# A change to a kernel

A Trainium2 kernel in raw Bass. Each change is traced through the code before it is run; then its result is given, and at the end why.

## The inputs

The reference program's inputs, by name, type and shape:

~~~text
x: float32 [3125, 256]
src: int32 [50000]
dst: int32 [50000]
edge_attr_128: float32 [50000, 128]
edge_attr_16: float32 [50000, 16]
edge_attr_64: float32 [50000, 64]
edge_weight1: float32 [50000, 1]
L0_gnn_W_in2f: float32 [256, 256]
L0_gnn_Wf1: float32 [64, 256]
L0_gnn_bf1: float32 [256]
L0_gnn_Wf2: float32 [256, 256]
L0_gnn_bf2: float32 [256]
L0_gnn_Wo1: float32 [256, 256]
L0_gnn_bo1: float32 [256]
L0_gnn_Wo2: float32 [256, 256]
L0_gnn_bo2: float32 [256]
L0_ffn_router_w: float32 [8, 256]
L0_ffn_w1: float32 [8, 256, 256]
L0_ffn_b1: float32 [8, 256]
L0_ffn_w2: float32 [8, 256, 256]
L0_ffn_b2: float32 [8, 256]
L1_gnn_W_l: float32 [256, 256]
L1_gnn_b_l: float32 [256]
L1_gnn_W_r: float32 [256, 256]
L1_gnn_b_r: float32 [256]
L1_gnn_W_e: float32 [16, 256]
L1_gnn_att: float32 [4, 64]
L1_gnn_W_res: float32 [256, 256]
L1_gnn_bias: float32 [256]
L1_ffn_Wg: float32 [256, 8]
L1_ffn_bg: float32 [8]
L1_ffn_W1: float32 [8, 256, 1024]
L1_ffn_b1: float32 [8, 1024]
L1_ffn_W2: float32 [8, 1024, 256]
L1_ffn_b2: float32 [8, 256]
L2_gnn_W1: float32 [256, 128]
L2_gnn_b1: float32 [128]
L2_gnn_W2: float32 [128, 64]
L2_gnn_b2: float32 [64]
L2_gnn_W3: float32 [64, 128]
L2_gnn_b3: float32 [128]
L2_gnn_W4: float32 [128, 256]
L2_gnn_b4: float32 [256]
L2_ffn_Wr: float32 [256, 8]
L2_ffn_br: float32 [8]
L2_ffn_W1: float32 [8, 256, 256]
L2_ffn_b1: float32 [8, 256]
L2_ffn_g1: float32 [8, 256]
L2_ffn_be1: float32 [8, 256]
L2_ffn_m1: float32 [8, 256]
L2_ffn_v1: float32 [8, 256]
L2_ffn_W2: float32 [8, 256, 256]
L2_ffn_b2: float32 [8, 256]
L2_ffn_g2: float32 [8, 256]
L2_ffn_be2: float32 [8, 256]
L2_ffn_m2: float32 [8, 256]
L2_ffn_v2: float32 [8, 256]
L2_ffn_Wo: float32 [8, 256, 256]
L2_ffn_bo: float32 [8, 256]
L3_gnn_Wn: float32 [256, 256]
L3_gnn_bn: float32 [256]
L3_gnn_We: float32 [256, 128]
L3_gnn_be: float32 [256]
L3_gnn_attn: float32 [1, 1, 256]
L3_ffn_gate_w: float32 [256, 8]
L3_ffn_gate_b: float32 [8]
L3_ffn_w1: float32 [8, 256, 1024]
L3_ffn_b1: float32 [8, 1024]
L3_ffn_w2: float32 [8, 1024, 256]
L3_ffn_b2: float32 [8, 256]
~~~

## The kernel

This version passes the check below. Parts that the changes do not touch are left out, as marked.

~~~python
from contextlib import ExitStack
import numpy as np
import concourse.bass as bass
from concourse import mybir
F32 = mybir.dt.float32
I32 = mybir.dt.int32
BF16 = mybir.dt.bfloat16
FP16 = mybir.dt.float16
U16 = mybir.dt.uint16
ALU = mybir.AluOpType
ACT = mybir.ActivationFunctionType
AX = mybir.AxisListType
P = 128
N = 3125
D = 256
DC = D // P
E = 50000
NT = -(-N // P)
NP = NT * P
TAIL = N - (NT - 1) * P
EC = E // P
EX = E - EC * P
PAIR = 2 * P
BATCH = 4
TWO = BATCH // 2
RING = 5
NB = -(-(E // PAIR + NT) // (TWO * RING)) * RING
# ... lines 28 to 35 left out
META = 4
SPAN = 512
# ... lines 38 to 40 left out
ITEMS = PAIRS + NT * (SPANS - 1)
UN = 5
NI = NT // UN
assert NT % UN == 0
def at(tensor, t, width):
    if isinstance(t, int):
        return tensor[:, t * width:(t + 1) * width]
    return tensor[:, bass.ds(t * width, width)]
class Placement:
    def __init__(self, nc, s, key, other, fields, weighted):
        self.key, self.other, self.fields, self.weighted = key, other, fields, weighted
        self.first = {}
        at_column = 0
        for name, width in fields:
# ... lines 55 to 57 left out
        self.width = at_column + META
        self.pos = self.meta = None
# ... lines 60 to 80 left out
    def sb(self, name, shape, dt=F32):
        return self.ctx.enter_context(self.nc.sbuf_tensor(f"{self.name}_{name}", shape, dt))
# ... lines 83 to 87 left out
class Net:
    def __init__(self, nc, arrays, ctx):
# ... lines 90 to 94 left out
        self.before = s.sb("before", [P, P])
# ... lines 96 to 98 left out
        self.columns = s.sb("columns", [P, P])
# ... lines 100 to 106 left out
        self.by_dst = Placement(nc, s, "dst", "src", (("edge_attr_128", 128), ("edge_attr_16", 16)), False)
# ... lines 108 to 111 left out
        self.counts = nc.dram_tensor("counts", [(ITEMS + P) * P, SPAN], U16, kind="Internal").ap()
# ... lines 113 to 116 left out
    def table(self, width):
        if width not in self.tables:
            self.tables[width] = self.nc.dram_tensor(f"table{width}", [NP, width], F32, kind="Internal").ap()
# ... lines 120 to 128 left out
def tiled(ap, width):
    return ap.rearrange("p (t d) -> p t d", d=width)
# ... lines 131 to 140 left out
        self.xn = s.sb("xn", [P, UN * D])
        self.xT = s.sb("xT", [P, UN * D])
# ... lines 143 to 148 left out
        self.normed = s.sem("normed")
# ... lines 150 to 184 left out
    def turn(self, pe, net, q, k, width=D, tick=None):
# ... lines 186 to 193 left out
    def keep(self, act, q, k, rows=P, chunks=DC):
# ... lines 195 to 199 left out
    def project(self, pe, q, k, out, weights, last=True):
# ... lines 201 to 204 left out
def setup(net):
# ... lines 206 to 244 left out
class Numbering:
    def __init__(self, s, shared, to, near, far, weight):
        self.to, self.near, self.far, self.weight = to, near, far, weight
# ... lines 248 to 273 left out
    def vector(self, dve, net):
        to, near, far = self.to, self.near, self.far
# ... lines 276 to 298 left out
        link(dve.tensor_copy(t["ahead"], t["ps"][:, 0, 0:NT]))
        link(dve.tensor_copy(t["count"], t["ps"][:, 1, 0:NT]))
        base, pairs, first = t["base"], t["pairs"], t["first"]
# ... lines 302 to 307 left out
        link(dve.scalar_tensor_tensor(base, first, float(PAIR), t["ahead"], ALU.mult, ALU.add))
        link(dve.tensor_scalar(base, base, -1.0, None, ALU.add))
        pos = (t["pos_a"], t["pos_b"])
# ... lines 311 to 345 left out
class CellNumbering:
    COLUMNS = 13
    GROUPS = EC // COLUMNS
# ... lines 349 to 352 left out
        self.to, self.near, self.far, self.weight, self.t = to, near, far, weight, shared
        assert self.COLUMNS * self.GROUPS == EC and self.OF_PART * self.COLUMNS == self.ROWS <= P and self.OF_PART % 2 == 0
        wide, cells, blocks = [P, EC + 1], [P, CELLS], [P, NT]
        self.key = s.sb("cell_key", wide)
# ... lines 357 to 361 left out
        self.before = s.sb("cell_before", [P, P], BF16)
# ... lines 363 to 385 left out
        self.first = s.sb("cell_first", blocks)
# ... lines 387 to 398 left out
        self.taken = s.sem("cell_taken")
# ... lines 400 to 417 left out
    def vector(self, dve, net):
        t, to, near, far = self.t, self.to, self.near, self.far
        key, a_i, b_i = self.key, t["part"], self.part_b
# ... lines 421 to 518 left out
    def tensor(self, pe, net):
        pe.sem_inc(self.hot_free, 2)
        pe.sem_inc(self.taken, 2)
# ... lines 522 to 550 left out
        for j in range(EC):
            g, c = divmod(j, self.COLUMNS)
            i, row = divmod(j, self.ROWS)
            if c == 0:
                pe.wait_ge(self.hot_ready, g + self.GROUPS + 2)
            out = self.ps[:, (g % 2 * self.COLUMNS + c) % 2, 0:CELLS]
            own = self.ident[0:self.ROWS, row:row + 1].to_broadcast([self.ROWS, P])
            pe.wait_ge(self.taken, j + 1)
            pe.matmul(out, self.before[:, :], self.hot[g % 2][:, c * KEYS:c * KEYS + CELLS], start=True, stop=False)
            pe.matmul(out, own, at(self.upto_high, i, CELLS), start=False, stop=False)
# ... lines 561 to 572 stand in the diff
        self.tick = s.sem(f"scatter_tick_{to.key}")
# ... lines 574 to 590 stand in the diff
        if self.placed is not None:
# ... lines 592 to 607 stand in the diff
                c = self.to.first[name]
                if j < EC:
                    rows = tiled(self.a[name][0:EC * P, :].rearrange("(p j) w -> p (j w)", p=P)[:, j * w:(j + w_j) * w], w)
                else:
                    rows = self.a[name][EC * P:E, :].unsqueeze(1)
                sp.dma_start(rec[:, :, c:c + w], rows).then_inc(self.left_loaded, 16)
    def scatter_left(self, pool):
        to = self.to
        pool.wait_ge(self.left_loaded, 16 * len(to.fields) * len(self.left))
        if self.placed is not None:
            pool.wait_ge(self.placed, self.chunks + 1)
        pool.sem_inc(self.tick, 1)
        for n, (j, w_j, p) in enumerate(self.left):
            pool.tensor_copy(tiled(self.rec[n][0:p, 0:w_j * to.width], to.width)[:, :, to.number:to.width],
                             to.meta[0:p, j * META:(j + w_j) * META].rearrange("p (j r) -> p j r", r=META))\
                .then_inc(self.left_copied, 1)
        pool.wait_ge(self.left_copied, len(self.left))
        for n, (j, w_j, p) in enumerate(self.left):
            for c in range(w_j):
# ... lines 627 to 633 stand in the diff
            to.pos = s.sb(f"pos_{to.key}", [P, EC + 1], I32)
            to.meta = s.sb(f"meta_{to.key}", [P, (EC + 1) * META])
            to.blanked = s.sem(f"blanked_{to.key}")
# ... lines 637 to 642 stand in the diff
def l0_gnn_nodes(net):
    nc, a = net.nc, net.a
    table = net.table(D)
    JC = 13
    CHUNKS = EC // JC
    DEEP = 3
    assert CHUNKS % DEEP == 0
    with ExitStack() as ctx:
# ... lines 651 to 657 left out
        by_dst = Numbering(s, shared, net.by_dst, dst, src, None)
        scatter = Scatter(s, net, net.by_src, JC, DEEP, CHUNKS, placed=by_src.pos_ready)
# ... lines 660 to 672 left out
        def _(sp):
            for name, into in (("src", src), ("dst", dst), ("edge_weight1", weight)):
                flat = a[name] if name != "edge_weight1" else a[name].rearrange("e o -> (e o)")
                sp.dma_start(into[:, 0:EC], flat[0:EC * P].rearrange("(p j) -> p j", p=P)).then_inc(ids_loaded, 16)
                sp.dma_start(into[0:EX, EC:EC + 1], flat[EC * P:E].rearrange("(p j) -> p j", j=1)).then_inc(ids_loaded, 16)
            sp.dma_start(wv, chunked(a["L0_gnn_W_in2f"])).then_inc(w_loaded, 16)
            sp.wait_ge(blank_step, 4)
            for to in (net.by_src, net.by_dst):
                sp.dma_start(to.records.rearrange("(p n t) r -> p n (t r)", p=P, t=BLANKS),
                             blank[to.key][:, :].unsqueeze(1).to_broadcast([P, ST // BLANKS, BLANKS * to.width])).then_inc(to.blanked, 16)
# ... lines 683 to 689 left out
            sp.wait_ge(net.by_dst.blanked, 16)
# ... lines 691 to 755 left out
class Gather:
    def __init__(self, s, net, placed, table, width, lo):
        self.net, self.placed, self.table, self.width, self.lo, self.n = net, placed, table, width, lo, placed.width - lo
        self.rec = [s.sb(f"rec{b}", [P, BATCH * self.n]) for b in range(RING)]
        self.idx = [s.sb(f"idx{b}", [P, BATCH], I32) for b in range(RING)]
        self.rows = [s.sb(f"rows{b}", [P, BATCH * width]) for b in range(RING)]
# ... lines 762 to 768 left out
        self.pool_tick = s.sem("pool_tick")
# ... lines 770 to 774 left out
    def load(self, sp, more=None):
        with sp.Fori(0, NB // RING) as i:
            for b in range(RING):
                self.load_batch(sp, i * RING + b, b)
                if more is not None:
                    more(sp, i * RING + b, b)
    def gather_batch(self, pool, q, b):
        pool.wait_ge(self.hot_ready, q + 1)
        pool.wait_ge(self.rows_free, q + 1)
        pool.sem_inc(self.pool_tick, 1)
        for k in range(BATCH):
            pool.indirect_dma_start(at(self.rows[b], k, self.width), None, self.table,
                                    bass.IndirectOffsetOnAxis(self.idx[b][:, k:k + 1], 0)).then_inc(self.rows_loaded[b], 16)
# ... lines 788 to 796 left out
    def columns(self, b, k, c, w):
# ... lines 798 to 832 left out
def block_of(eng, placed, pair):
    return eng.value_load(placed.block_row[0:1, bass.ds(pair, 1)], min_val=0, max_val=NT - 1)
def open_sums(net, pe, ps, opens):
    width = ps.shape[1]
    for lo in range(0, width, 512):
# ... lines 838 to 844 stand in the diff
    WIDE = BATCH * P
# ... lines 846 to 852 stand in the diff
        bf1_low = s.sb("bf1_low", [P, HC])
        bf1_cols = s.sb("bf1_cols", [P, HC * P])
# ... lines 855 to 866 left out
        loaded = s.sem("loaded")
# ... lines 868 to 999 left out
        def _(act):
# ... lines 1001 to 1007 left out
            def power(q, i, b):
                for c in range(HC):
                    act.wait_ge(hidden, HC * q + c + 1)
                    act.wait_ge(hid_ready, HC * q + c + 1)
                    act.activation(raised[c][:, :], ps_h[:, c, :], ACT.Abs, bias=bf1[:, c:c + 1]).then_inc(sized, 1)
# ... lines 1013 to 1015 left out
                for c in range(HC):
                    act.wait_ge(powered, HC * q + c + 1)
                    act.activation(raised[c][:, :], raised[c][:, :], ACT.Ln, bias=half[:, :], scale=0.5).then_inc(logged, 1)
# ... lines 1019 to 1027 left out
THIRD = (0, 1, 2, 0, 1)
def third_free(q):
# ... lines 1030 to 1042 stand in the diff
        bo1_low = s.sb("bo1_low", [P, DC])
        bo1_cols = s.sb("bo1_cols", [P, DC * P])
# ... lines 1045 to 1050 left out
        loaded = s.sem("loaded")
# ... lines 1052 to 1062 left out
        def _(sp):
# ... lines 1064 to 1068 left out
            for q in range(CHUNKS):
                scatter.load(sp, q, q // DEEP, q % DEEP)
            scatter.load_left(sp)
        @block.gpsimd
        def _(pool):
# ... lines 1074 to 1080 stand in the diff
            dve.wait_ge(loaded, 80)
            link(dve.memset(half[:, :], 0.5))
# ... lines 1083 to 1130 left out
        def _(act):
# ... lines 1132 to 1134 left out
            def power(t, i, b):
# ... lines 1136 to 1143 left out
                act.activation(raised[b][:, :], raised[b][:, :], ACT.Ln, bias=half[:, :], scale=0.5).then_inc(logged, 1)
            skewed(act, (0, lambda t, i, b: f.keep(act, t, b)), (2, power), ring=UN, total=NT)
GROUP = UN * P
# ... lines 1147 to 1149 left out
def moe(net, name, router, bias, layers, last, last_bias):
    nc, a = net.nc, net.a
    with ExitStack() as ctx:
        s = net.scope(name, ctx)
        xT = s.sb("xT", [P, DC * NP])
        logits = s.sb("logits", [P, NT * EXPERTS])
        mix = s.sb("mix", [P, NT * EXPERTS])
        moe_front(net, name, logits, router, xT=xT)
# ... lines 1158 to 1164 stand in the diff
        s = net.scope(name + "f", ctx)
        f = Front(s)
        rows = s.sb("rows", [EXPERTS, D])
# ... lines 1168 to 1172 left out
        copied = s.sem("copied")
        kept = s.sem("kept")
        logits_ready = s.sem("logits_ready")
        pool_tick = s.sem("pool_tick")
# ... lines 1177 to 1191 stand in the diff
                    if xn is not None:
                        pool.wait_ge(f.normed, t + 1)
                        pool.sem_inc(pool_tick, 1)
                        pool.tensor_copy(at(xn, t, D), at(f.xn, k, D)).then_inc(copied, 1)
                        continue
                    pool.wait_ge(f.xT_ready, UN + t + 1)
                    pool.sem_inc(pool_tick, 1)
                    for c in range(DC):
                        ins = pool.tensor_copy(xT[:, bass.ds(c * NP + t * P, P)], f.lhsT(k, c))
                    ins.then_inc(copied, 1)
        @block.vector
        def _(dve):
# ... lines 1204 to 1213 left out
            def normalize(t, i, k):
                if xn is not None:
                    dve.wait_ge(copied, t + 1)
# ... lines 1217 to 1219 left out
            def keep(t, i, k):
                if keeps_tokens:
                    dve.wait_ge(f.normed, t + 1)
                    dve.tensor_tensor(at(net.x, t, D), at(net.x, t, D), at(f.xn, k, D), ALU.add).then_inc(kept, 1)
            def logit(t, i, k):
                dve.wait_ge(f.projected, UN + t + 1)
                dve.sem_inc(dve_tick, 1)
                dve.tensor_copy(at(logits, t, EXPERTS), ps[:, THIRD[k], 0:EXPERTS]).then_inc(logits_ready, 1)
# ... lines 1228 to 1243 left out
        def _(act):
            f.start_scalar(act)
            f.root(act, net)
            with act.Fori(0, NI) as i:
                for k in range(UN):
                    t = i * UN + k
                    if xT is not None:
                        act.wait_ge(copied, t + 1)
# ... lines 1252 to 1262 left out
def softmax_experts(dve, link, act_exp, vals, best, out, total):
    link(dve.tensor_reduce(best[:, :], by_expert(vals), AX.X, ALU.max))
    link(dve.tensor_tensor(by_expert(out), by_expert(vals), over_experts(best), ALU.subtract))
    act_exp()
# ... lines 1267 to 1273 stand in the diff
            s = net.scope(name + "c", ctx)
            lg = s.sb("lg", [P, NT * EXPERTS])
# ... lines 1276 to 1287 left out
            loaded = s.sem("loaded")
# ... lines 1289 to 1294 left out
            if to:
                ahead = s.sb("ahead", [P, NT * EXPERTS])
                either = s.sb("either", [P, NT * EXPERTS])
                start = s.sb("start", [P, EXPERTS])
                groups = s.sb("groups", [P, EXPERTS])
                groups_i = s.sb("groups_i", [P, EXPERTS], I32)
                slot = s.sb("slot", [P, NT])
                room = s.sb("room", [P, NT])
                group_no_i = s.sb("group_no_i", [P, to.groups], I32)
# ... lines 1304 to 1314 stand in the diff
                act.wait_ge(to_power, 1)
                act.activation(power[:, :], power[:, :], ACT.Exp).then_inc(powered, 1)
# ... lines 1317 to 1322 left out
                        .then_inc(counted, 1)
            @block.gpsimd
# ... lines 1325 to 1330 stand in the diff
                def act_exp():
                    dve.sem_inc(to_power, 1)
                    dve.wait_ge(powered, 1)
                if bias is None:
                    link(dve.tensor_copy(lg[:, :], logits[:, :]))
# ... lines 1336 to 1426 left out
def moe_bias(net, name, mix, bias, acc):
    nc = net.nc
    with ExitStack() as ctx:
        s = net.scope(name + "b", ctx)
        rows = s.sb("rows", [EXPERTS, D])
# ... lines 1432 to 1435 left out
        loaded = s.sem("loaded")
        taken = s.sem("taken")
# ... lines 1438 to 1481 left out
def moe_experts(net, name, xT, mix, acc, layers, last):
# ... lines 1483 to 1488 left out
    with ExitStack() as ctx:
# ... lines 1490 to 1517 left out
        def load(sp, e, b):
            for l, (w, _, _) in enumerate(layers):
                k, n = a[w].shape[1], a[w].shape[2]
                flat = a[w].rearrange("e k n -> (e k) n")[bass.ds(e * k, k), :]
                sp.dma_start(w_in[l][b][:, :].rearrange("p (c n) -> p c n", n=n), chunked(flat)).then_inc(w_loaded[b], 16)
            k = last.shape[1]
            flat = last.rearrange("e k n -> (e k) n")[bass.ds(e * k, k), :]
            sp.dma_start(tiled(w_out[b][:, :], D), chunked(flat)).then_inc(w_loaded[b], 16)
# ... lines 1526 to 1578 left out
        def _(act):
# ... lines 1580 to 1585 left out
            with act.Fori(0, EXPERTS // 2) as i:
                for b in range(2):
# ... lines 1588 to 1595 left out
                    with act.Fori(0, NI) as g:
                        q = e * NI + g
                        for l, (_, vs, func) in enumerate(layers):
# ... lines 1599 to 1601 left out
                            for c in range(halves[l]):
                                half, m = divmod(c, widths[l + 1])
                                act.wait_ge(products, q * H + starts[l] + c + 1)
                                act.activation(hT[l][:, m * GROUP + half * PART:m * GROUP + (half + 1) * PART],
                                               ps_h[:, c % 4, 0:PART], func,
                                               bias=own[l][0][:, m:m + 1],
# ... lines 1608 to 1610 left out
        def _(dve):
# ... lines 1612 to 1622 left out
            for l, (_, vs, _) in enumerate(layers):
                if len(vs) > 1:
                    bias, gain, shift, mean, var = (t[:, :] for t in vec[l])
# ... lines 1626 to 1640 left out
SLICE = 2 * P
class Counting:
    EACH = 12
    HOTS = 3
    HALF = PAIRS // 2
    def __init__(self, s, net, groups):
        self.net, self.placed, self.groups = net, net.by_src, groups
# ... lines 1648 to 1653 left out
        self.meta = net.work[0:self.HALF, 7 * self.run:7 * self.run + 2 * PAIR * 2]
# ... lines 1655 to 1779 left out
    def store(self, act, g, b, u):
        n = g * self.EACH + u
        act.wait_ge(self.total_ready, n + 2)
        act.dma_start(self.net.counts[bass.ds(n * P, P), :], self.total[b * self.EACH + u][:, :]).then_inc(self.total_stored[b], 16)
    def end_scalar(self, act):
        for n in range(2):
            act.wait_ge(self.total_stored[n], 16 * self.EACH * (self.groups // 2 + 1))
class Dispatch:
    def __init__(self, net, s, choices, groups, capacity):
        self.choices, self.groups, self.capacity = choices, groups, capacity
        self.slot_in = [s.sb(f"slot_in{c}", [P, NT], I32) for c in range(choices)]
        self.slot_out = [s.sb(f"slot_out{c}", [P, NT], I32) for c in range(choices)] if capacity else self.slot_in
        self.weight = [s.sb(f"weight{c}", [P, NT]) for c in range(choices)]
# ... lines 1793 to 1809 stand in the diff
    with ExitStack() as ctx:
        s = net.scope(name + "s", ctx)
        scattered = s.sem("scattered")
        if counting:
            ps = s.ps("ps", [P, 7, 512])
        block = ctx.enter_context(nc.Block())
        if counting:
# ... lines 1817 to 1826 left out
        def _(pool):
            if counting:
                counting.prepare_pool(pool)
            pool.wait_ge(net.tokens_cleared, 16)
            pool.sem_inc(net.tick, 1)
            for t in range(NT):
                rows = P if t < NT - 1 else TAIL
                for c in range(to.choices):
                    pool.indirect_dma_start(to.tokens, bass.IndirectOffsetOnAxis(to.slot_in[c][0:rows, t:t + 1], 0),
# ... lines 1836 to 1842 stand in the diff
    BANKS = FC // 2
    TILES = SLICE // P
    with ExitStack() as ctx:
# ... lines 1846 to 1848 left out
        rows = [s.sb(f"rows{b}", [P, TILES * D]) for b in range(2)]
        xT = [s.sb(f"xT{b}", [P, DC * SLICE]) for b in range(2)]
# ... lines 1851 to 1860 left out
        loaded = s.sem("loaded")
# ... lines 1862 to 1874 left out
        dve_tick = s.sem("dve_tick")
# ... lines 1876 to 1881 stand in the diff
            return eng.value_load(to.expert_row[0:1, bass.ds(g, 1)], min_val=0, max_val=EXPERTS - 1)
        def of_expert(w, e):
            return chunked(a[w].rearrange("e k n -> (e k) n")[bass.ds(e * a[w].shape[1], a[w].shape[1]), :])
        @block.sync
        def _(sp):
            sp.dma_start(b1_rows[:, :], a[b1].rearrange("e (c p) -> (e c) p", p=P)).then_inc(loaded, 16)
            sp.dma_start(b2_all[:, :], spread(a[b2].rearrange("e d -> (e d)"))).then_inc(loaded, 16)
            def load_in(g, i, b):
                e = expert_of(sp, g)
                sp.wait_ge(turned, g + 1)
                sp.dma_start(tiled(rows[b][:, :], D),
                             to.tokens[bass.ds(g * SLICE, SLICE), :].rearrange("(t p) d -> p t d", p=P)).then_inc(rows_loaded[b], 16)
                sp.wait_ge(hidden, (g + 1) * BANKS)
                sp.dma_start(w_in[b][:, :].rearrange("p (c n) -> p c n", c=DC), of_expert(w1, e)).then_inc(w_in_loaded[b], 16)
            def load_out(g, i, b):
                e = expert_of(sp, g)
# ... lines 1898 to 1903 stand in the diff
            pe.sem_inc(hidden, 2 * BANKS)
            pe.sem_inc(outs, 2 * TILES)
            if counting:
                counting.start_tensor(pe)
# ... lines 1908 to 1954 left out
            def last(g, i, b):
# ... lines 1956 to 1959 left out
        def _(act):
# ... lines 1961 to 1965 left out
            def activate(g, i, b):
                e = expert_of(act, g)
                act.wait_ge(outs, (g + 1) * TILES)
                for n in range(BANKS):
                    act.wait_ge(hidden, (g + 2) * BANKS + n + 1)
                    act.sem_inc(act_tick, 1)
                    for m in (2 * n, 2 * n + 1):
# ... lines 1973 to 1978 stand in the diff
                        counting.store(act, g, b, u)
            skewed(act, (0, activate), (1, store), **run)
            if counting:
                counting.end_scalar(act)
        @block.vector
        def _(dve):
# ... lines 1985 to 1989 left out
            def keep(g, i, b):
                dve.wait_ge(turned, g + 3)
                dve.wait_ge(hidden, (g + 1) * BANKS)
                dve.tensor_copy(xT[b][:, :], ps_t[:, :]).then_inc(xT_ready, 1)
# ... lines 1994 to 2021 left out
            def last(g, i, b):
                if isinstance(g, int) and g == to.groups - 1:
                    put_out(g, i, b, lambda t: None)
            if counting:
                counting.start_vector(dve)
            skewed(dve, (1, count_first), (0, keep), (1, finish), (2, last), **run)
# ... lines 2028 to 2033 stand in the diff
                               tiled(y[b][:, :], D)).then_inc(stored[b], 16)
                pool.wait_ge(stored[b], i * 16 + 16)
                pool.sem_inc(y_free, 1)
            pool.sem_inc(y_free, 2)
            skewed(pool, (0, store), **run)
def moe_combine(net, name, to):
    nc = net.nc
    LARGEST = float(np.finfo(np.float32).max)
    with ExitStack() as ctx:
        s = net.scope(name + "o", ctx)
        rows = [s.sb(f"rows{c}", [P, NT * D]) for c in range(to.choices)]
        fixed = s.sb("fixed", [P, 3])
        chain = s.sem("chain")
        gathered = [s.sem(f"gathered{i}") for i in range(NI)]
# ... lines 2048 to 2050 left out
        def _(pool):
            for t in range(NT):
                for c in range(to.choices):
                    pool.indirect_dma_start(at(rows[c], t, D), None, to.outputs,
                                            bass.IndirectOffsetOnAxis(to.slot_out[c][:, t:t + 1], 0)).then_inc(gathered[t // UN], 16)
        @block.vector
        def _(dve):
            if not to.capacity:
                for t in range(NT):
                    if t % UN == 0:
                        dve.wait_ge(gathered[t // UN], 16 * to.choices * UN)
                    for c in range(to.choices):
                        if c:
                            dve.wait_ge(step, t * (to.choices - 1) + c)
# ... lines 2065 to 2084 left out
CAPACITY = max(1, -(-5 * N // (4 * EXPERTS)))
ROOM = -(-CAPACITY // SLICE) * SLICE
# ... lines 2087 to 2093 stand in the diff
def l2_ffn(net):
    def names(n):
# ... lines 2096 to 2098 left out
def l3_ffn(net):
    moe_sparse(net, "l3f", net.a["L3_ffn_gate_w"], net.a["L3_ffn_gate_b"], "capacity", 1, EXPERTS * ROOM // SLICE,
               "L3_ffn_w1", "L3_ffn_b1", ACT.Relu, "L3_ffn_w2", "L3_ffn_b2")
ATTR_PRODUCTS = ((0, 0), (0, 1), (0, 2), (1, 0), (1, 1), (1, 2), (2, 0), (2, 1))
def edge_means(net):
# ... lines 2104 to 2108 left out
    with ExitStack() as ctx:
        s = net.scope("means", ctx)
        n = placed.width - lo
        rec = [s.sb(f"rec{b}", [P, BATCH * n]) for b in range(RING)]
# ... lines 2113 to 2122 left out
        loaded = [s.sem(f"loaded{b}") for b in range(RING)]
# ... lines 2124 to 2144 left out
        def _(sp):
            def load(q, i, b):
                sp.wait_ge(turned, q + 1)
                sp.dma_start(tiled(rec[b][:, :], n), batch_records(placed.records, q, lo, placed.width))\
                    .then_inc(loaded[b], 16)
            def keep(q, i, b):
                sp.wait_ge(kept, RING + q + 1)
                sp.dma_start(net.attr_parts[bass.ds(q * P, P), :], partsT[b][:, :]).then_inc(stored[b], 16)
# ... lines 2153 to 2175 left out
        def _(act):
            act.sem_inc(kept, RING)
            def first(q, i, b):
# ... lines 2179 to 2194 left out
        def _(dve):
# ... lines 2196 to 2205 left out
            def last(q, i, b):
# ... lines 2207 to 2220 left out
def gat_edges(net, name, heads, each, table, lo, logits_of, tops=None):
# ... lines 2222 to 2227 left out
    with ExitStack() as ctx:
# ... lines 2229 to 2265 left out
        logits = logits_of(s, g, ps_x, nodehot, logit, logit_ready, nodehot_ready)
# ... lines 2267 to 2432 left out
class L1Logits:
    SLOPE = 0.2
    def __init__(self, net, xr, att, s, g, ps_x, nodehot, logit, logit_ready, nodehot_ready):
        self.net, self.xr, self.att, self.g = net, xr, att, g
# ... lines 2437 to 2442 left out
        self.loaded = s.sem("we_loaded")
# ... lines 2444 to 2451 left out
        self.pool_tick = s.sem("e_pool_tick")
    def load(self, sp):
        sp.dma_start(self.we[:, :], self.net.a["L1_gnn_W_e"]).then_inc(self.loaded, 16)
        sp.wait_ge(self.split_step, 5)
        for n, (_, part) in enumerate(ATTR_PRODUCTS):
            sp.dma_start(self.we_parts[n * 16:(n + 1) * 16, :], self.we_part[part][:, :]).then_inc(self.parts_laid, 16)
# ... lines 2458 to 2520 left out
def l1_gnn(net):
# ... lines 2522 to 2535 left out
def l1_nodes(net, xr, res, att, own_logit):
# ... lines 2537 to 2540 left out
    with ExitStack() as ctx:
# ... lines 2542 to 2551 left out
        loaded = s.sem("loaded")
# ... lines 2553 to 2573 left out
        def _(dve):
# ... lines 2575 to 2580 left out
            def left(t, i, k):
# ... lines 2582 to 2586 left out
                dve.tensor_tensor(at(res, t, D), ps[:, THIRD[k], 512:512 + D], bs["bias"][:, :], ALU.add)
# ... lines 2588 to 2690 left out
def gcn_dense(net, hs):
    nc, a = net.nc, net.a
    WIDE = 10
    HALF = SPAN // 2
# ... lines 2695 to 2705 left out
    with ExitStack() as ctx:
        s = net.scope("l2d", ctx)
        counts = [s.sb(f"counts{b}", [P, SPAN], U16) for b in range(NT)]
# ... lines 2709 to 2715 left out
        bias = {n: s.sb(n, [P, 1]) for n in ("L2_gnn_b1", "L2_gnn_b2")}
# ... lines 2717 to 2720 left out
        loaded = s.sem("loaded")
# ... lines 2722 to 2733 left out
        taken = s.sem("taken")
# ... lines 2735 to 2843 left out
        def _(dve):
# ... lines 2845 to 2849 left out
            def scale(n):
# ... lines 2851 to 2857 left out
                for h in range(2 if halved(c, g) else 1):
                    own, first = slice(h * k_in, (h + 1) * k_in), g * SPAN + h * HALF
# ... lines 2860 to 2941 left out
        loaded = s.sem("loaded")
# ... lines 2943 to 2977 left out
def l2_gnn(net):
# ... lines 2979 to 2981 left out
class L3Logits:
    SLOPE = 0.01
    def __init__(self, net, wide, s, g, ps_x, nodehot, logit, logit_ready, nodehot_ready):
        self.net, self.wide, self.g, self.logit, self.logit_ready = net, wide, g, logit, logit_ready
# ... lines 2986 to 2989 left out
    def load(self, sp):
        pass
# ... lines 2992 to 3027 left out
def l3_gnn(net):
# ... lines 3029 to 3034 left out
def l3_nodes(net, wide):
# ... lines 3036 to 3038 left out
    with ExitStack() as ctx:
# ... lines 3040 to 3056 left out
        loaded = s.sem("loaded")
# ... lines 3058 to 3082 left out
        def _(dve):
# ... lines 3084 to 3097 left out
            def bias(t, i, k):
# ... lines 3099 to 3107 left out
            def finish(t, i, k):
                dve.wait_ge(dotted, t + 1)
                dve.tensor_scalar(h[:, bass.ds(t * W + D, 1)], dot[:, k:k + 1], const[:, :], None, ALU.add).then_inc(h_ready, 1)
# ... lines 3111 to 3138 left out
def l3_finish(net):
    nc = net.nc
    W = D + 1
    with ExitStack() as ctx:
# ... lines 3143 to 3147 left out
        acc = tiled(net.work[:, 0:NT * W], W)
        @block.vector
        def _(dve):
            link = Chain(dve, chain)
            link(dve.tensor_scalar(share[:, :], acc[:, :, D], 1e-16, None, ALU.add))
# ... lines 3153 to 3159 stand in the diff
        for stage in STAGES:
            stage(net)
# ... lines 3162 to 3175 left out
def kernel(**inputs):
# ... lines 3177 to 3180 left out
    for name, value in inputs.items():
        arrays[f"in_{name}"] = np.ascontiguousarray(value)
        aps[name] = nc.dram_tensor(f"in_{name}", value.shape, mybir.dt.from_np(arrays[f"in_{name}"].dtype),
                                   kind="ExternalInput").ap()
# ... lines 3185 to 3188 left out
~~~

## The check

Each version is built for the chip and then run in the instruction-level simulator with its race detector on. The run must end, and the outputs must be finite and agree with the reference within bounds. A version can fail by a data race, a semaphore race, a deadlock, NaN or inf, wrong values, a read of memory that it has not written, or a refusal by the build. The simulator fills memory that was never written with NaN and refuses most reads of bytes that still belong to an earlier tile.

## Change 1, to the kernel above

~~~diff
--- before.py
+++ after.py
@@ -561,12 +561,12 @@
             pe.matmul(out, own, at(self.upto_low, i, CELLS), start=False, stop=True).then_inc(self.run_ready, 1)
 class Scatter:
     def __init__(self, s, net, to, columns, ring, chunks, first=0, last=True, placed=None):
-        self.to, self.a, self.columns, self.ring, self.chunks = to, net.a, columns, ring, chunks
+        self.to, self.a, self.ring, self.chunks, self.first = to, net.a, ring, chunks, first
+        self.columns = (columns,) * ring if isinstance(columns, int) else columns
         self.placed = placed
-        assert first % columns == 0
-        self.ahead = first // columns
-        self.rec = [s.sb(f"rec_{to.key}{b}", [P, columns * to.width]) for b in range(ring)]
-        self.pos_at = [s.sb(f"pos_at_{to.key}{b}", [P, columns], I32) for b in range(ring)]
+        assert len(self.columns) == ring and chunks % ring == 0
+        self.rec = [s.sb(f"rec_{to.key}{b}", [P, self.columns[b] * to.width]) for b in range(ring)]
+        self.pos_at = [s.sb(f"pos_at_{to.key}{b}", [P, self.columns[b]], I32) for b in range(ring)]
         self.loaded = [s.sem(f"loaded_{to.key}{b}") for b in range(ring)]
         self.scattered = [s.sem(f"scattered_{to.key}{b}") for b in range(ring)]
         self.copied = s.sem(f"copied_{to.key}")
@@ -574,17 +574,22 @@
         self.left_loaded = s.sem(f"left_loaded_{to.key}")
         self.left_copied = s.sem(f"left_copied_{to.key}")
         self.left_scattered = s.sem(f"left_scattered_{to.key}")
-        done = first + chunks * columns
-        self.left = [(j, min(columns, EC - j), P) for j in range(done, EC, columns)] + [(EC, 1, EX)] if last else []
+        done = first + chunks // ring * sum(self.columns)
+        self.left = []
+        if last:
+            most = self.columns[0]
+            self.left = [(j, min(most, EC - j), P) for j in range(done, EC, most)] + [(EC, 1, EX)]
+    def taken(self, i, b, width):
+        start, n = (i * sum(self.columns) + sum(self.columns[0:b]) + self.first) * width, self.columns[b] * width
+        return slice(start, start + n) if isinstance(i, int) else bass.ds(start, n)
     def load(self, sp, q, i, b):
         if not isinstance(i, int) or i:
-            sp.wait_ge(self.scattered[b], i * 16 * self.columns)
+            sp.wait_ge(self.scattered[b], i * 16 * self.columns[b])
         rec = tiled(self.rec[b][:, :], self.to.width)
         for name, w in self.to.fields:
             c = self.to.first[name]
             rows = self.a[name][0:EC * P, :].rearrange("(p j) w -> p (j w)", p=P)
-            sp.dma_start(rec[:, :, c:c + w], tiled(rows[:, bass.ds((q + self.ahead) * (self.columns * w), self.columns * w)], w))\
-                .then_inc(self.loaded[b], 16)
+            sp.dma_start(rec[:, :, c:c + w], tiled(rows[:, self.taken(i, b, w)], w)).then_inc(self.loaded[b], 16)
     def scatter(self, pool, q, i, b):
         to = self.to
         pool.wait_ge(self.loaded[b], (i + 1) * 16 * len(to.fields))
@@ -592,16 +597,16 @@
             pool.wait_ge(self.placed, q + 1)
         pool.sem_inc(self.tick, 1)
         pool.tensor_copy(tiled(self.rec[b][:, :], to.width)[:, :, to.number:to.width],
-                         at(to.meta, q + self.ahead, self.columns * META).rearrange("p (j r) -> p j r", r=META)).then_inc(self.copied, 1)
-        pool.tensor_copy(self.pos_at[b][:, :], at(to.pos, q + self.ahead, self.columns)).then_inc(self.copied, 1)
+                         to.meta[:, self.taken(i, b, META)].rearrange("p (j r) -> p j r", r=META)).then_inc(self.copied, 1)
+        pool.tensor_copy(self.pos_at[b][:, :], to.pos[:, self.taken(i, b, 1)]).then_inc(self.copied, 1)
         pool.wait_ge(self.copied, 2 * q + 2)
         pool.sem_inc(self.tick, 1)
-        for j in range(self.columns):
+        for j in range(self.columns[b]):
             pool.indirect_dma_start(to.records, bass.IndirectOffsetOnAxis(self.pos_at[b][:, j:j + 1], 0),
                                     at(self.rec[b], j, to.width), None).then_inc(self.scattered[b], 16)
     def load_left(self, sp):
-        for b in range(self.ring):
-            sp.wait_ge(self.scattered[b], self.chunks // self.ring * 16 * self.columns)
+        for b in range(self.ring if self.chunks else 0):
+            sp.wait_ge(self.scattered[b], self.chunks // self.ring * 16 * self.columns[b])
         for n, (j, w_j, p) in enumerate(self.left):
             rec = tiled(self.rec[n][0:p, 0:w_j * self.to.width], self.to.width)
             for name, w in self.to.fields:
@@ -627,7 +632,7 @@
                 pool.indirect_dma_start(to.records, bass.IndirectOffsetOnAxis(to.pos[0:p, j + c:j + c + 1], 0),
                                         self.rec[n][0:p, c * to.width:(c + 1) * to.width], None).then_inc(self.left_scattered, 16)
         pool.wait_ge(self.left_scattered, 16 * sum(w_j for _, w_j, _ in self.left))
-def l0_gnn(net):
+def layer_0(net):
     with ExitStack() as ctx:
         s = net.scope("l0", ctx)
         for to in (net.by_src, net.by_dst):
@@ -637,6 +642,7 @@
         l0_gnn_nodes(net)
         l0_gnn_edges(net)
         l0_gnn_update(net)
+        l0_ffn(net)
 def batch_records(records, q, lo, hi):
     rows = records[bass.ds(q * (BATCH * P), BATCH * P), :]
     return rows.rearrange("(t p) r -> p t r", p=P)[:, :, lo:hi]
@@ -838,7 +844,17 @@
         n = min(512, width - lo)
         ins = pe.matmul(ps[:, lo:lo + n], net.zeros[:, 0:P], net.zeros[:, 0:n], start=opens, stop=not opens)
     return ins
-BESIDE = EC // NB * NB
+class Beside:
+    EDGES = (2, 1, 2, 1, 2)
+    UPDATE, UPDATES = 5, 15
+    FRONT = 7
+    GROUP, GROUPS = 3, 32
+    of_edges = NB // RING * sum(EDGES)
+    of_update = of_edges + UPDATE * UPDATES
+    of_front = of_update + FRONT * NI
+    of_groups = of_front + GROUP * GROUPS
+    LEFT = EC - of_groups
+    assert 0 < LEFT <= 12
 def l0_gnn_edges(net):
     nc, a = net.nc, net.a
     HC = D // P
@@ -846,7 +862,7 @@
     with ExitStack() as ctx:
         s = net.scope("l0e", ctx)
         g = Gather(s, net, net.by_src, net.table(D), D, 0)
-        scatter = Scatter(s, net, net.by_dst, BESIDE // NB, RING, NB, last=False)
+        scatter = Scatter(s, net, net.by_dst, Beside.EDGES, RING, NB, last=False)
         wf1 = s.sb("wf1", [64, D])
         wf2 = s.sb("wf2", [P, HC * D])
         bf1 = s.sb("bf1", [P, HC])
@@ -1030,13 +1046,12 @@
     return UN + q - 1
 def l0_gnn_update(net):
     nc, a = net.nc, net.a
-    JC = 10
     DEEP = 3
-    CHUNKS = (EC - BESIDE) // JC // DEEP * DEEP
+    CHUNKS = Beside.UPDATES
     with ExitStack() as ctx:
         s = net.scope("l0u", ctx)
         f = Front(s)
-        scatter = Scatter(s, net, net.by_dst, JC, DEEP, CHUNKS, first=BESIDE)
+        scatter = Scatter(s, net, net.by_dst, Beside.UPDATE, DEEP, CHUNKS, first=Beside.of_edges, last=False)
         wo1 = s.sb("wo1", [P, DC * D])
         wo2 = s.sb("wo2", [P, DC * D])
         bo1 = s.sb("bo1", [P, DC])
@@ -1074,7 +1089,6 @@
             with pool.Fori(0, CHUNKS // DEEP) as i:
                 for b in range(DEEP):
                     scatter.scatter(pool, i * DEEP + b, i, b)
-            scatter.scatter_left(pool)
         @block.vector
         def _(dve):
             link = Chain(dve, set_up)
@@ -1158,7 +1172,7 @@
         choose("all")(net, name, logits, bias, mix)
         moe_bias(net, name, mix, a[last_bias], net.x)
         moe_experts(net, name, xT, mix, net.x, layers, a[last])
-def moe_front(net, name, logits, router, keeps_tokens=False, xT=None, xn=None):
+def moe_front(net, name, logits, router, keeps_tokens=False, xT=None, xn=None, beside=None):
     nc, a = net.nc, net.a
     by_expert = router.shape[0] == EXPERTS
     with ExitStack() as ctx:
@@ -1177,15 +1191,28 @@
         dve_tick = s.sem("dve_tick")
         block = ctx.enter_context(nc.Block())
         wv = w[:, :].rearrange("p (c n) -> p c n", c=DC)
+        scatter = Scatter(s, net, beside, Beside.FRONT, NI, NI, first=Beside.of_update, last=False) if beside else None
         @block.sync
         def _(sp):
             if by_expert:
                 sp.dma_start(rows[:, :], router).then_inc(w_loaded, 16)
             else:
                 sp.dma_start(wv, chunked(router)).then_inc(w_loaded, 16)
+            if beside:
+                for b in range(NI):
+                    scatter.load(sp, b, 0, b)
+                scatter.load_left(sp)
         @block.gpsimd
         def _(pool):
             pool.sem_inc(copied, UN)
+            if beside:
+                for t in range(NT):
+                    pool.wait_ge(f.normed, t + 1)
+                    pool.sem_inc(pool_tick, 1)
+                    pool.tensor_copy(at(xn, t, D), at(f.xn, t % UN, D)).then_inc(copied, 1)
+                    if t % UN == UN - 1:
+                        scatter.scatter(pool, t // UN, 0, t // UN)
+                return
             with pool.Fori(0, NI) as i:
                 for k in range(UN):
                     t = i * UN + k
@@ -1267,7 +1294,7 @@
     link(dve.tensor_reduce(total[:, :], by_expert(out), AX.X, ALU.add))
     link(dve.reciprocal(total[:, :], total[:, :]))
     link(dve.tensor_tensor(by_expert(out), by_expert(out), over_experts(total), ALU.mult))
-def choose(kind):
+def choose(kind, beside=None):
     def stage(net, name, logits, bias, mix):
         nc = net.nc
         with ExitStack() as ctx:
@@ -1304,11 +1331,14 @@
                 group_no = s.sb("group_no", [P, to.groups])
                 number = s.sb("number", [P, to.groups])
                 numbered = s.sem("numbered")
+            scatter = Scatter(s, net, beside, Beside.LEFT, 2, 0, first=Beside.of_groups) if beside else None
             block = ctx.enter_context(nc.Block())
             @block.sync
             def _(sp):
                 if bias is not None:
                     sp.dma_start(bias_row[:, :], spread(bias)).then_inc(loaded, 16)
+                if beside:
+                    scatter.load_left(sp)
             @block.scalar
             def _(act):
                 power = {"probs": probs, "pair": total, "all": probs, "capacity": probs}[kind]
@@ -1325,6 +1355,8 @@
             def _(pool):
                 if to:
                     pool.iota(group_no_i[:, :], pattern=[[1, to.groups]], base=0, channel_multiplier=0).then_inc(numbered, 1)
+                if beside:
+                    scatter.scatter_left(pool)
             @block.vector
             def _(dve):
                 link = Chain(dve, chain)
@@ -1793,17 +1825,18 @@
         self.expert_row = s.sb("expert_row", [P, groups], I32)
         self.tokens = net.dispatch["tokens"][0:groups * SLICE, :]
         self.outputs = net.dispatch["outputs"][0:groups * SLICE, :]
-def moe_sparse(net, name, router, bias, kind, choices, groups, w1, b1, func, w2, b2, keeps_tokens=False, counts=False):
+def moe_sparse(net, name, router, bias, kind, choices, groups, w1, b1, func, w2, b2, keeps_tokens=False, counts=False,
+               beside=None):
     with ExitStack() as ctx:
         s = net.scope(name, ctx)
         xn = s.sb("xn", [P, NT * D])
         logits = s.sb("logits", [P, NT * EXPERTS])
         to = Dispatch(net, s, choices, groups, kind == "capacity")
-        moe_front(net, name, logits, router, keeps_tokens, xn=xn)
-        choose(kind)(net, name, logits, bias, to)
+        moe_front(net, name, logits, router, keeps_tokens, xn=xn, beside=beside)
+        choose(kind, beside)(net, name, logits, bias, to)
         counting = Counting(s, net, groups) if counts else None
         moe_scatter(net, name, xn, to, counting)
-        moe_groups(net, name, to, w1, b1, func, w2, b2, counting)
+        moe_groups(net, name, to, w1, b1, func, w2, b2, counting, beside)
         moe_combine(net, name, to)
 def moe_scatter(net, name, xn, to, counting):
     nc = net.nc
@@ -1836,7 +1869,7 @@
                                             xn[0:rows, t * D:(t + 1) * D], None, bounds_check=to.groups * SLICE - 1,
                                             oob_is_err=False).then_inc(scattered, 16)
             pool.wait_ge(scattered, 16 * NT * to.choices)
-def moe_groups(net, name, to, w1, b1, func, w2, b2, counting):
+def moe_groups(net, name, to, w1, b1, func, w2, b2, counting, beside=None):
     nc, a = net.nc, net.a
     F = a[w1].shape[2]
     FC = F // P
@@ -1876,6 +1909,8 @@
         act_tick = s.sem("act_tick")
         pe_tick = s.sem("pe_tick")
         pool_tick = s.sem("pool_tick")
+        scatter = Scatter(s, net, beside, Beside.GROUP, 2, Beside.GROUPS, first=Beside.of_front, last=False) if beside else None
+        assert beside is None or to.groups == Beside.GROUPS
         block = ctx.enter_context(nc.Block())
         run = dict(ring=2, total=to.groups)
         def expert_of(eng, g):
@@ -1898,6 +1933,8 @@
                 sp.wait_ge(outs, (g + 1) * TILES)
                 sp.dma_start(w_out[b][:, :].rearrange("p (c n) -> p c n", c=FC), of_expert(w2, e)).then_inc(w_out_loaded[b], 16)
             skewed(sp, (0, load_in), (1, load_out), **run)
+            if beside:
+                scatter.load_left(sp)
         @block.tensor
         def _(pe):
             pe.sem_inc(turned, 2)
@@ -1973,6 +2010,8 @@
                         ins = act.activation(at(hT[b], m, SLICE), ps_h[:, n, (m % 2) * SLICE:(m % 2 + 1) * SLICE], func,
                                              bias=b1_cols[:, bass.ds(e * FC + m, 1)])
                     ins.then_inc(active, 1)
+                if beside:
+                    scatter.load(act, g, i, b)
             def store(g, i, b):
                 if counting:
                     for u in range(counting.EACH):
@@ -2028,6 +2067,8 @@
         @block.gpsimd
         def _(pool):
             def store(g, i, b):
+                if beside:
+                    scatter.scatter(pool, g, i, b)
                 pool.wait_ge(y_ready, (g + 2) * TILES)
                 pool.sem_inc(pool_tick, 1)
                 pool.dma_start(to.outputs[bass.ds(g * SLICE, SLICE), :].rearrange("(t p) d -> p t d", p=P),
@@ -2087,7 +2128,7 @@
 assert ROOM // SLICE == 2
 def l0_ffn(net):
     moe_sparse(net, "l0f", net.a["L0_ffn_router_w"], None, "probs", 2, 2 * N // SLICE + EXPERTS,
-               "L0_ffn_w1", "L0_ffn_b1", ACT.Gelu, "L0_ffn_w2", "L0_ffn_b2", keeps_tokens=True)
+               "L0_ffn_w1", "L0_ffn_b1", ACT.Gelu, "L0_ffn_w2", "L0_ffn_b2", keeps_tokens=True, beside=net.by_dst)
 def l1_ffn(net):
     moe_sparse(net, "l1f", net.a["L1_ffn_Wg"], net.a["L1_ffn_bg"], "pair", 2, 2 * N // SLICE + EXPERTS,
                "L1_ffn_W1", "L1_ffn_b1", ACT.Gelu, "L1_ffn_W2", "L1_ffn_b2", counts=True)
@@ -3153,7 +3194,7 @@
             link(dve.reciprocal(share[:, :], share[:, :]))
             link(dve.tensor_tensor(tiled(out[:, :], D), acc[:, :, 0:D], share[:, :].unsqueeze(2).to_broadcast([P, NT, D]), ALU.mult))
             link(dve.scalar_tensor_tensor(net.x[:, :], out[:, :], 0.0, net.x[:, :], ALU.max, ALU.add))
-STAGES = (setup, l0_gnn, l0_ffn, edge_means, l1_gnn, l1_ffn, l2_gnn, l2_ffn, l3_gnn, l3_ffn)
+STAGES = (setup, layer_0, edge_means, l1_gnn, l1_ffn, l2_gnn, l2_ffn, l3_gnn, l3_ffn)
 def build(nc, arrays, out):
     with ExitStack() as ctx:
         net = Net(nc, arrays, ctx)
~~~

### Trace

1. Hunks in order.
 - `Scatter`: per-slot `self.columns`, new `taken(i, b, width)`. `rec`, `pos_at` and the waits on `scattered[b]` follow it. `left` is built only if `last`.
 - `l0_gnn` becomes `layer_0` and calls `l0_ffn`, so `pos_dst`, `meta_dst` live longer.
 - `Beside` holds the shares. The edges use ring 5, the update ring 3 with `last=False` and no `scatter_left`.
 - `moe_front`: ring-5 Scatter, pool loop unrolled. `choose`: the leftovers. `moe_groups`: ring-2 Scatter, loads on act, scatters on pool. `STAGES` is shortened.

2. Do the shares cover every column once? EC = 50000 // 128 = 390 and EX = 80. NT = 25, so NB = ceil(220 / 10) * 5 = 110. Edges: 22 * 8 = 176. Update: 5 * 15 gives 251. Front: 7 * 5 gives 286. Groups: 3 * 32 gives 382. LEFT = 8, inside `assert 0 < LEFT <= 12`. In `choose`, `done` = 382 and `most` = 8, so `left` is (382, 8, 128) and (390, 1, 80). That is two entries for two `rec` tiles of 8 columns. The cover is exact.

3. `taken` by hand, in the edges. At i=0, b=0 it starts at 0 with 2 columns. At i=0, b=1 it starts at 2 with 1. At i=10, b=3 it is 80 + 5 = 85 with 1. At i=21, b=4 it is 168 + 6 = 174 with 2, ending at 176. Load and meta use the same function with widths w, META and 1, so fields, meta and pos agree. The wait before trip i is `i * 16 * self.columns[b]`, and slot b gets 16 per column, so slot 1 at i=1 waits for 16 and slot 0 for 32.

4. Is `i` right in calls that are not shown? The edges' calls of `scatter.load` are left out. The pre-change wait was also scaled by `i`: a larger value than the trip would hang it and a smaller one would release a slot early. The new address now depends on `i` where it used q; its value in the edges is not visible. The update's printed `scatter.load(sp, q, q // DEEP, q % DEEP)` gives ints, so slices: q=14 gives i=4, b=2, start 176 + 60 + 10 = 246, ending at 251. The nodes' Scatter keeps JC = 13, with 30 chunks in ring 3 and `left` only (390, 1, 80).

5. The removed `scatter_left` in the update took with it the wait on `left_scattered`. Its `left` is now empty. sp still runs `scatter.load_left(sp)`, which waits `15 // 3 * 16 * 5` = 400 on each slot, the full count of 25 scatters. The block therefore cannot end with one in flight.

6. `moe_front`. Pool runs t = 0..24: it waits `f.normed`, copies slot `t % UN`, and increments `copied`. After t = 4, 9, 14, 19, 24 it calls `scatter(pool, t // UN, 0, t // UN)`. Each slot is used once: `loaded[b]` >= 32 from two field DMAs, and `copied_dst` >= 2, 4, .. 10. Can it stall the normalisation for ever? `dve.wait_ge(copied, t + 1)` leans on pool, while pool leans on sp's loads. Those wait for no slot, because i is the int 0. There is no cycle. sp ends by waiting for 112 per slot.

7. Here `Scatter` is made after `block = ctx.enter_context(nc.Block())`, on the same `ExitStack`, unlike in the other two new places. Do its tiles and semaphores vanish before the block closes? On exit the tiles are released first. No instruction or new tile follows inside that `with`, so nothing can take those bytes meanwhile. Whether releasing a semaphore emits anything is decided in the unprinted scope code. This remains a risk, without a printed fault.

8. `choose`. With chunks = 0, `load_left` skips the slot waits. It loads 2 entries * 2 fields, so `left_loaded` reaches 64, which is what pool waits for. `left_copied` reaches 2 before the scatters, and the last wait is 16 * 9 = 144. `rec[1][0:80, ...]` and `to.meta[0:80, 1560:1564]` are in bounds. `placed` is None, and numbering finished in an earlier block.

9. `moe_groups`, rec[b] reuse. act's `load(g)` waits `scattered[b]` >= i * 48, which is every scatter of the earlier trips on that slot. The Trainium skill's DMA page makes the full count the proof that data has landed; each slot has its own semaphore, and the next trip's loads start only behind `scattered`. Pool rewrites `pos_at[b]` after `loaded[b]` >= (i+1) * 32, which follows act's wait, so the old offsets are no longer being read. The last trip, g = 31, i = 15, b = 1, starts at 90 + 3 + 286 = 379 and ends at 382. sp then waits 16 * 48 = 768.

10. Can act and pool wait on each other? act at `load(g)` needs scatter(g-2), so pool must finish store(g-3). That needs y(g-3), hence PE and DVE work on groups whose activations act has already issued. DVE reaches y(g-3), in finish(g-2), after keep(g-1), whose `hidden` wait of g * BANKS, with `2 * BANKS` given at the start, asks only for groups through g-3. Conversely, scatter(g) needs load(g), after activate(g), which waits `outs` (g+1) * TILES, with 2 * TILES pre-given: outputs through g-2. No output of g itself is needed, and pool's late store(g-1) is fed by activations already done. There is no cycle in the printed waits. The inner lines of PE and `skewed` are left out; `stored[b], i * 16 + 16` shows that `i` counts slot visits.

11. Are the records read too early? Edges gather from `net.by_src`, which is complete after the nodes. `net.by_dst` gets its last rows in `moe_groups`, whose block ends before `edge_means`. Tokens and outputs are other tensors.

12. Legality. Pool copies are SBUF to SBUF, act may issue plain DMAs (HWDGE), and indirect ones stay on pool. The dispatch assert needs 2 * 3125 // 256 + EXPERTS = 24 + 8 = 32 if EXPERTS is 8; that definition is not printed.

13. Space. `pos` and `meta` for two placements add 2 * 7820 = 15640 bytes to the FFN. Records are 148 floats, so the front adds about 21 KiB and the groups about 3.5 KiB. The full total cannot be formed.

14. Weighing. No printed line gives a certain failure. The riskiest new access is act's reuse of `rec[b]` in the groups, closed by `wait_ge(self.scattered[b], i * 16 * self.columns[b])`. Remaining doubts are the Scatter made inside an open block, and space. The forecast is that the version passes.

Verdict before the run: it passes the check (chance of passing: 70 in 100).

### Result

The version passed the check. It also gave the right result on a Trainium2 chip.

## Why change 1 passed

A near version deadlocked:

~~~text
DeadlockException: Deadlock detected!
simulate(): machine quiescent with 5 timeline(s) still parked — deadlock:
  Core 0: SP waits for PL, PL waits for DVE, DVE waits for PE, PE waits for SP.
  The program has branches, so an instruction said to be still to come may never run.
  Core 0: SP is stuck at I-38437 (FusedRegOps, just before kernel.py:592): l0fg_scattered_dst0 (Sem128) is 0 and must be >= 48. PL I-9837 (DMACopy, kernel.py:605) would add 16, but comes 7 instructions after I-9827, where PL is stuck; 5 more instructions would add to it.
[cut]
~~~

From that version to this one:

~~~diff
--- before.py
+++ after.py
@@ -1923,6 +1923,4 @@
             sp.dma_start(b2_all[:, :], spread(a[b2].rearrange("e d -> (e d)"))).then_inc(loaded, 16)
             def load_in(g, i, b):
-                if beside:
-                    scatter.load(sp, g, i, b)
                 e = expert_of(sp, g)
                 sp.wait_ge(turned, g + 1)
@@ -2013,4 +2011,6 @@
                                              bias=b1_cols[:, bass.ds(e * FC + m, 1)])
                     ins.then_inc(active, 1)
+                if beside:
+                    scatter.load(act, g, i, b)
             def store(g, i, b):
                 if counting:
@@ -2068,10 +2068,10 @@
         def _(pool):
             def store(g, i, b):
+                if beside:
+                    scatter.scatter(pool, g, i, b)
                 pool.wait_ge(y_ready, (g + 2) * TILES)
                 pool.sem_inc(pool_tick, 1)
                 pool.dma_start(to.outputs[bass.ds(g * SLICE, SLICE), :].rearrange("(t p) d -> p t d", p=P),
                                tiled(y[b][:, :], D)).then_inc(stored[b], 16)
-                if beside:
-                    scatter.scatter(pool, g, i, b)
                 pool.wait_ge(stored[b], i * 16 + 16)
                 pool.sem_inc(y_free, 1)
~~~

The easiest place to break was the reuse of `rec[b]` in `moe_groups`, where loads of the moved columns must wait for earlier scatters without stopping the queue that feeds PE.

In the near version sp called `scatter.load(sp, g, i, b)` first in `load_in`, ahead of the `rows` and `w_in` loads, while pool called `scatter.scatter` only after waiting for `y_ready` and issuing the output DMA. The message shows the ring: SP parked with `l0fg_scattered_dst0` at 0, needing 48, which is `i * 16 * self.columns[b]` at i=1, b=0, so g=2. PL's adding DMA came 7 instructions after the one where it was stuck. PL waited for DVE, DVE for PE, and PE for SP. Likely PL stood at `y_ready` for group 0, while PE stood behind a load that sp had not issued; the message names neither wait.

This version breaks two links. The load is on act, after `activate(g)`'s work is issued, so sp waits for `scattered` only in `load_left`, after its last group load. Pool scatters before `pool.wait_ge(y_ready, (g + 2) * TILES)`, so scatter(g) needs only its own load and earlier stores. Either move alone: not run. The deciding rule comes from code and message: an in-order queue must not wait for something that needs its own later instructions.

The trace in hindsight. The forecast was right. Step 10 decided it, with step 9 for reuse; step 14 names the reuse wait but leaves the near hang to step 10.

Step 4 holds: "its value in the edges is not visible" is a fair mark of left-out lines. Step 13's "about 21 KiB" is a little high for the 148 floats that the printed lines give. `rec` in the front takes 5 slots of 7 columns, 35 records of at least 148 floats, 592 bytes, so 20720 bytes, or 20.2 KiB, plus 140 bytes of `pos_at`. Lines 55 to 57, which could widen a record, are left out, so the figure stands as an estimate.

Steps 4, 7, 10, 12 and 13 rested partly on left-out lines. The pass settles, for the simulator, the Scatter made inside an open block, the space and the EXPERTS count.

To carry over. When side work is woven into a pipelined loop, follow each new wait on an in-order queue to the instruction that satisfies it, and check that this instruction does not depend on later work of the waiting queue.
